# A change to a kernel

A Trainium2 kernel in raw Bass. Each change is traced through the code before it is run; then its result is given, and at the end why.

## The inputs

From the reference program:

~~~python
kernel_name = 'mk_macaron_d1_jaxref_r8_b0f5b7'
~~~

The reference program's inputs, by name, type and shape:

~~~text
L0_attn_x: float32 [16, 256, 128]
L0_attn_W_attn: float32 [128, 384]
L0_attn_b_attn: float32 [384]
L0_attn_W_proj: float32 [128, 128]
L0_attn_b_proj: float32 [128]
L0_ffn_Wg: float32 [16, 128]
L0_ffn_bg: float32 [16]
L0_ffn_Wgu: float32 [16, 128, 256]
L0_ffn_bgu: float32 [16, 256]
L0_ffn_Wd: float32 [16, 128, 128]
L0_ffn_bd: float32 [16, 128]
~~~

## The kernel

This version passes the check below. Parts that the changes do not touch are left out, as marked.

~~~python
from contextlib import ExitStack
import numpy as np
import concourse.bass as bass
from concourse import mybir
F32 = mybir.dt.float32
F32R = mybir.dt.float32r
BF16 = mybir.dt.bfloat16
I32 = mybir.dt.int32
U32 = mybir.dt.uint32
ALU = mybir.AluOpType
ACT = mybir.ActivationFunctionType
AX = mybir.AxisListType
P = 128
B, T, C = 16, 256, 128
N = B * T
NT = N // P
QUAD = 4
NQ = NT // QUAD
EARLY = 2
E, TOPK, F = 16, 2, 128
ROW = C + 1
REGION = N + P
TILES = N * TOPK // P + E
UNROLL = 8
DUOS = UNROLL // 2
TURNS = TILES // UNROLL
ALPHA, LIMIT, EPS = 1.702, 7.0, 1e-5
ROUND = 1.5 * 2.0 ** 23
EW = 2 * F + C
NEG = -1e30
H, D = 16, 8
SCALE = D ** -0.5
GRP = 4
QT = T // P
HALF = P // 2
PARTS = HALF // D
ROWS_V = HALF + D
SLOTS = 4
UNITS = SLOTS * GRP
TURNS_A = B // SLOTS
K_ID, K_TRI = 0, 128
K_E, K_BASE, K_ROW, K_ROW128, K_BASEP = 256, 272, 288, 289, 290
K_U = 291
K_MQ, K_MK = 323, 451
K_SEL = 579
K_EW = K_SEL + GRP * P
K_NUM = K_EW + E
K_NONE = K_NUM + NT * TOPK
K_W = K_NONE + TILES
# ... lines 50 to 72 left out
    def __init__(self, eng, sem):
        self.eng, self.sem, self.count, self.turns = eng, sem, 0, 0
    def mark(self, ins):
        ins.then_inc(self.sem, 1)
        self.count += 1
        return self.count + self.turns
    def wait(self, value=None):
        self.eng.wait_ge(self.sem, self.count + self.turns if value is None else value)
# ... lines 81 to 87 left out
def build_block(nc, x, w_g, b_g, w_gu, w_d, b_gu, b_d, b_attn, b_proj, w_attn, w_proj, konst, out):
    ctx = ExitStack()
    with ctx:
        def sb(name, shape, dt=F32):
            return ctx.enter_context(nc.sbuf_tensor(name, shape, dt))
        def sem(name):
            return ctx.enter_context(nc.semaphore(name))
        banks = ctx.enter_context(nc.psum_tensor("banks", [P, 8, 512], F32))
        bank = [banks[:, i, :] for i in range(8)]
        rows_dram = nc.dram_tensor("rows_by_expert", (P + E * REGION, ROW), F32, kind="Internal").ap()
        stack_dram = [[nc.dram_tensor(f"{n}_by_part{i}", (P, PARTS, QUAD * P), BF16, kind="Internal").ap() for i in range(2)] for n in "qk"]
        results_dram = nc.dram_tensor("results_by_token", ((N * TOPK + TILES * P), C), F32, kind="Internal").ap()
        xs = sb("x_resident", [P, QT + NT, C])
        xr = xs[:, QT:, :]
        kc = sb("konst_sb", [P, K_W])
        ident = kc[:, K_ID:K_ID + P]
# ... lines 104 to 106 left out
        wg = sb("wg", [P, E])
        bg = sb("bg", [P, E])
        w_all = sb("w_experts", [P, E * EW])
        zeros = sb("zeros", [P, ROW])
        NB = E + 1
# ... lines 112 to 117 left out
        rows = vz.rearrange("p a w -> p (a w)")[:, 0:NT * TOPK * ROW].rearrange("p (n k c) -> p n k c", n=NT, k=TOPK)
        st6 = sb("st6", [P, NT, 6])
        mv = sb("mv", [P, NT, 2])
        veps = sb("veps", [P, NT])
        rstd = sb("rstd", [P, NT])
        neghalf = sb("neghalf", [P, NT])
        xnT = sb("xnT", [P, 2, QUAD * P])
        lg = sb("lg", [P, NQ, QUAD, E])
# ... lines 126 to 133 left out
        rank = sb("rank", [P, NQ, QUAD, E])
# ... lines 135 to 151 left out
        xt = sb("xt", [P, UNROLL, ROW])
        goes_to = sb("goes_to", [P, UNROLL], I32)
        xT = sb("xT", [P, 2, 2 * P])
        sig = sb("sig", [P, 2, 2, F])
        upc = sb("upc", [P, 2, 2, F])
        gT = sb("gT", [P, 2, 2 * P])
        ysb = sb("ysb", [P, DUOS, 2, C])
        w_in = sb("w_attn_sb", [P, 3 * C])
        w_out = sb("w_proj_sb", [P, C])
        bqk = sb("bqk", [P, 2])
# ... lines 162 to 180 left out
        rsum = sb("rsum", [P, QT * 2 * P])
        yT = sb("yT", [P, QT * P])
        spare = sb("spare", [P, 1])
        a_yg = sb("yg", [P, QUAD * TOPK, C])
        last_results = vz.rearrange("p a w -> p (a w)")[:, 0:NT * TOPK * C].rearrange("p (n c) -> p n c", n=NT)
        s_const = sem("s_const")
        s_wexp = sem("s_wexp")
# ... lines 188 to 193 left out
        s_veps = sem("s_veps")
        s_rstd = sem("s_rstd")
        s_xn = sem("s_xn")
        s_xnTp = sem("s_xnTp")
        s_xnT = sem("s_xnT")
        s_logit = sem("s_logit")
        s_mask = sem("s_mask")
        s_rank = sem("s_rank")
        s_pos = sem("s_pos")
        s_scat = sem("s_scat")
# ... lines 204 to 226 left out
        s_asetup = sem("s_asetup")
        s_number = sem("s_number")
        s_copy = sem("s_copy")
        a_comb = sem("a_comb")
        a_mid = sem("a_mid")
        a_got = sem("a_got")
        a_veps = sem("a_veps")
# ... lines 234 to 255 left out
        a_x2 = sem("a_x2")
# ... lines 257 to 260 left out
        PAIRS = TILES // 2
# ... lines 262 to 289 left out
        def _(sp):
# ... lines 291 to 311 left out
            for f in range(2):
# ... lines 313 to 325 left out
                    for r in registers(nc, sp, tab[0:1, bass.ds(e * 4 + 2 * TILES, 4)], E * REGION):
                        sp.dma_start(rows_dram[bass.ds(r, P), :], zeros[:, :]).then_inc(s_zero, 16)
                sp.wait_ge(s_zero, 16 * (1 + E * (f + 1)))
                sp.wait_ge(s_scat, 16 * NT * TOPK * (f + 1))
                def rows_of_tiles(turn, u):
                    return registers(nc, sp, tab[0:1, bass.ds(turn * UNROLL + (TILES + u), 4)], E * REGION)
                def load_tile(r, u):
                    sp.dma_start(xt[:, u, :], rows_dram[bass.ds(r, P), :]).then_inc(s_xt[u], 16)
# ... lines 334 to 352 left out
        def _(pool):
# ... lines 354 to 356 left out
            for f in range(2):
                if f == 1:
                    def load_results(x):
                        pool.dma_start(a_yg.rearrange("p (n k) c -> p n (k c)", n=QUAD), results_t[:, bass.ds(x * QUAD, QUAD), :]).then_inc(a_got, 16)
                    def root_and_parts(x):
                        pool.wait_ge(a_veps, x)
                        nc.gpsimd.tensor_tensor(a_rs[:, :], a_ve[:, :], neghalf[:, 0:QUAD], ALU.pow).then_inc(a_rstd, 1)
                        for which in range(2):
                            pool.wait_ge(s_pool, 2)
                            pool.wait_ge(a_rest[which], x)
                            nc.gpsimd.tensor_copy(parts[which][:, 1, :], rest[which][:, :]).then_inc(a_mid, 1)
                            pool.wait_ge(a_mid, x * 2 + (which - 1))
                            nc.gpsimd.tensor_tensor(parts[which][:, 2, :], rest[which][:, :], parts[which][:, 1, :],
                                                    ALU.subtract).then_inc(a_low[which], 1)
# ... lines 371 to 373 left out
                        load_results(x)
                        root_and_parts(x)
                    root_and_parts(B // 2)
                def root(early, lo, hi):
                    pool.wait_ge(s_veps, f * 2 + early + 1)
                    nc.gpsimd.tensor_tensor(rstd[:, lo:hi], veps[:, lo:hi], neghalf[:, lo:hi], ALU.pow).then_inc(s_rstd, 1)
                def scatter(q):
                    pool.wait_ge(s_pos, f * NQ + q + 1)
                    pool.wait_ge(s_copy, f * NQ + q + 1)
                    if q == 0:
                        pool.wait_ge(s_number, 2 + f)
                    for i in range(QUAD):
                        t = QUAD * q + i
                        for k in range(TOPK):
                            c = t * TOPK + k
                            pool.indirect_dma_start(
                                out=rows_dram, out_offset=bass.IndirectOffsetOnAxis(ap=posi[:, c:c + 1], axis=0),
                                in_=rows[:, t, k, :], in_offset=None).then_inc(s_scat, 16)
                root(0, 0, EARLY * QUAD)
                scatter(0)
                root(1, EARLY * QUAD, NT)
                for q in range(1, NQ):
                    scatter(q)
                if f == 0:
                    pool.wait_ge(s_scat, 16 * NT * TOPK)
                    nc.gpsimd.memset(vz[:, :, :], 0.0).then_inc(s_pool, 1)
                    pool.wait_ge(s_pool, 3)
                    nc.gpsimd.memset(vz[:, :, :].rearrange("p a (j w) -> p a j w", j=GRP)[:, :, :, P // 4:P // 4 + D], 1.0).then_inc(s_vz, 1)
# ... lines 402 to 408 left out
                                in_=ysb[:, k, i, :], in_offset=None).then_inc(s_store[k], 16)
                for k in range(DUOS):
                    pool.wait_ge(s_store[k], 32 * TURNS * (f + 1))
        def attention_scalar(act):
            def evac_xT(x):
                act.wait_ge(a_Tp, x + 1)
                nc.scalar.activation(xaT[:, :], bank[7][:, :], ACT.Identity).then_inc(a_xT, 1)
            def high(which, x):
# ... lines 417 to 433 left out
            def evac_sums(b):
                act.wait_ge(a_pv, (b + 1) * GRP)
                act.wait_ge(a_y, b * 2 + 2)
                nc.scalar.activation(ysum[:, :], bank[6][:, :], ACT.Identity).then_inc(a_ysum, 1)
# ... lines 438 to 444 left out
            def unit(t, s):
                t, s = t + s // UNITS, s % UNITS
                steps = Steps(t, s)
                if steps.max_next:
                    evac_max(*after(t, s, 1))
                exp(t, s)
                if steps.q is not None:
                    high(0, steps.q)
                if steps.k is not None:
                    high(1, steps.k)
                if steps.v is not None:
                    evac_v(steps.v, steps.half)
                if steps.x is not None:
                    evac_xT(steps.x)
                if steps.sums is not None:
                    evac_sums(steps.sums)
            attention_loop(act, unit, None)
            evac_sums(B - 1)
        @block.scalar
        def _(act):
            for f in range(2):
                if f == 1:
                    attention_scalar(act)
                for q in range(NQ):
                    act.wait_ge(s_xn, f * NQ + q + 1)
                    nc.scalar.activation(rows[:, QUAD * q:QUAD * q + QUAD, 1, 0:C], rows[:, QUAD * q:QUAD * q + QUAD, 0, 0:C],
                                         ACT.Identity).then_inc(s_copy, 1)
                    act.wait_ge(s_xnTp, f * NQ + q + 1)
                    if q >= 2:
                        act.wait_ge(s_logit, f * NQ + q - 1)
                    nc.scalar.activation(xnT[:, q % 2, :], bank[q % 2][:, :], ACT.Identity).then_inc(s_xnT, 1)
                act.wait_ge(s_mask, (f + 1) * NQ)
                nc.scalar.activation(wts[:, 0, :], gap[:, :], ACT.Sigmoid).then_inc(s_wts, 1)
                nc.scalar.activation(wts[:, 1, :], gap[:, :], ACT.Sigmoid, scale=-1.0).then_inc(s_wts, 1)
                def evac_x(t, k):
                    n = t * DUOS + k + f * PAIRS
                    act.wait_ge(s_xTp, n + 1)
                    nc.scalar.activation(xT[:, k % 2, :], bank[k % 2][:, 0:2 * P], ACT.Identity).then_inc(s_xT, 1)
                def sigmoid(t, k):
                    n = t * DUOS + k + f * PAIRS
                    act.wait_ge(s_gu, n + 1)
                    nc.scalar.activation(sig[:, k % 2, :, :], bank[2 + k % 2][:, :].rearrange("p (n w) -> p n w", n=2)[:, :, 0:F],
                                         ACT.Sigmoid, scale=ALPHA).then_inc(s_sig, 1)
                def evac_g(t, k):
                    n = t * DUOS + k + f * PAIRS
                    act.wait_ge(s_gTp, n + 1)
                    nc.scalar.activation(gT[:, k % 2, :], bank[4 + k % 2][:, 0:2 * P], ACT.Identity).then_inc(s_gT, 1)
                def evac_y(t, k):
                    n = t * DUOS + k + f * PAIRS
                    act.wait_ge(s_y, n + 1)
                    beyond_first(act, s_store[k], (t + f * TURNS) * 32)
                    nc.scalar.activation(ysb[:, k, :, :].rearrange("p n c -> p (n c)"), bank[6 + k % 2][:, 0:2 * P],
                                         ACT.Identity).then_inc(s_ysb[k], 1)
                expert_pipeline(act, evac_x, sigmoid, evac_g, evac_y)
            for k in range(DUOS):
                act.wait_ge(s_store[k], 32 * TURNS * 2)
            for q in range(0, NQ, 2):
                act.dma_start(last_results[:, q * QUAD:(q + 1) * QUAD, :], results_t[:, q * QUAD:(q + 1) * QUAD, :]).then_inc(s_got[q], 16)
        def attention_vector(dve, ch):
            def row(x, i):
                return xr[:, bass.ds(x * QUAD + i, 1), :].rearrange("p a c -> p (a c)")
            def combine(x):
# ... lines 507 to 519 left out
            def stats(x):
                dve.wait_ge(a_comb, x + 1)
                ch.mark(nc.vector.memset(spare[:, :], 0.0))
                for i in range(QUAD):
                    ch.mark(nc.vector.bn_stats(a_st6[:, i, :], row(x, i)))
                settle()
                for i in range(QUAD):
                    ch.mark(nc.vector.bn_aggr(a_mv[:, i, :], a_st6[:, i, :]))
                ch.wait()
                nc.vector.tensor_scalar(a_ve[:, :], a_mv[:, :, 1], EPS, None, ALU.add).then_inc(a_veps, 1)
            def normalise(x):
                dve.wait_ge(a_rstd, x + 1)
                beyond_first(dve, a_Tp, x)
                for i in range(QUAD):
                    last = nc.vector.tensor_scalar(xa[:, i, :], row(x, i), a_mv[:, i, 0:1], a_rs[:, i:i + 1], ALU.subtract, ALU.mult)
                last.then_inc(a_xn, 1)
# ... lines 536 to 577 left out
            def unit(t, s):
                t, s = t + s // UNITS, s % UNITS
                steps = Steps(t, s)
                if steps.scores_next:
                    row_max(*after(t, s, 2))
                if steps.q is not None:
                    split_rest(0, steps.q)
                if steps.k is not None:
                    split_rest(1, steps.k)
                if steps.divide is not None:
                    divide(steps.divide, s % GRP - 1)
                if steps.add is not None:
                    add_attention(steps.add)
                if steps.combine is not None:
                    combine(steps.combine)
                    stats(steps.combine)
                if steps.normalise is not None:
                    normalise(steps.normalise)
            attention_loop(dve, unit, (ch, ATT_CHAIN))
            for half in range(2):
                divide(B - 1, half)
            add_attention(B - 1)
        @block.vector
        def _(dve):
# ... lines 602 to 612 left out
            nc.vector.memset(xs[:, 0:QT, :], 0.0).then_inc(s_asetup, 1)
            nc.vector.tensor_copy(select[:, :, :].rearrange("p a k -> p (a k)"), kc[0:3 * GRP, K_SEL:K_SEL + GRP * P]).then_inc(s_asetup, 1)
            for f in range(2):
                if f == 1:
                    attention_vector(dve, ch)
                nc.vector.tensor_copy(rows[:, :, :, C:ROW].rearrange("p n k a -> p (n k a)"),
                                      kc[:, K_NUM:K_NUM + NT * TOPK]).then_inc(s_number, 1)
                def stats(q):
                    if f == 0:
                        dve.wait_ge(s_x[q], 16)
                    for t in range(QUAD * q, QUAD * q + QUAD):
                        ch.mark(nc.vector.bn_stats(st6[:, t, :], xr[:, t, :]))
                    ch.wait()
                    for t in range(QUAD * q, QUAD * q + QUAD):
                        ch.mark(nc.vector.bn_aggr(mv[:, t, :], st6[:, t, :]))
                def variances(q0, q1):
                    ch.wait()
                    ts = slice(QUAD * q0, QUAD * q1)
                    nc.vector.tensor_scalar(veps[:, ts], mv[:, ts, 1], EPS, None, ALU.add).then_inc(s_veps, 1)
                def normalise(q):
                    dve.wait_ge(s_rstd, f * 2 + (1 if q < EARLY else 2))
                    for t in range(QUAD * q, QUAD * q + QUAD):
                        last = nc.vector.tensor_scalar(rows[:, t, 0, 0:C], xr[:, t, :], mv[:, t, 0:1], rstd[:, t:t + 1],
                                                       ALU.subtract, ALU.mult)
                    last.then_inc(s_xn, 1)
                def top2(q):
                    ts = slice(QUAD * q, QUAD * q + QUAD)
                    dve.wait_ge(s_logit, f * NQ + q + 1)
                    ch.mark(nc.vector.tensor_tensor(lg[:, q, :, :], bank[2 + q % 2][:, 0:QUAD * E].rearrange("p (n e) -> p n e", n=QUAD),
                                                    bg[:, :].unsqueeze(1).to_broadcast([P, QUAD, E]), ALU.add))
                    ch.wait()
                    for i in range(QUAD):
                        ch.mark(nc.vector.max(mx[:, QUAD * q + i, :], lg[:, q, i, :]))
                    ch.wait()
                    for i in range(QUAD):
                        ch.mark(nc.vector.max_index(mi[:, QUAD * q + i, :], mx[:, QUAD * q + i, :], lg[:, q, i, :]))
                    ch.mark(nc.vector.tensor_tensor(gap[:, ts], mx[:, ts, 0], mx[:, ts, 1], ALU.subtract))
                    ch.wait()
                    ch.mark(nc.vector.tensor_copy(mif[:, ts, :], mi[:, ts, 0:TOPK]))
                    ch.wait()
                    ch.mark(nc.vector.tensor_tensor(
                        oh[:, ts, :, :].rearrange("p n k e -> p (n k) e"),
                        kc[:, K_E:K_E + E].unsqueeze(1).to_broadcast([P, QUAD * TOPK, E]),
                        mif[:, ts, :].rearrange("p n k -> p (n k)").unsqueeze(2).to_broadcast([P, QUAD * TOPK, E]), ALU.is_equal))
                    ch.wait()
                    ch.mark(nc.vector.tensor_tensor(mask[:, ts, :], oh[:, ts, 0, :], oh[:, ts, 1, :], ALU.add))
                    ch.wait()
                    ch.mark(nc.vector.tensor_reduce(msum[:, q, :], mask[:, ts, :].rearrange("p n e -> p e n"), AX.X, ALU.add))
                    ch.wait()
                    nc.vector.tensor_tensor(macc[:, q + 1, :], macc[:, q, :], msum[:, q, :], ALU.add).then_inc(s_mask, 1)
                def positions(q):
                    dve.wait_ge(s_rank, f * NQ + q + 1)
                    ch.mark(nc.vector.tensor_tensor(rank[:, q, :, :], bank[4 + q % 2][:, 0:QUAD * E].rearrange("p (n e) -> p n e", n=QUAD),
                                                    kc[:, K_BASE:K_BASE + E].unsqueeze(1).to_broadcast([P, QUAD, E]), ALU.add))
                    ch.wait()
                    for k in range(TOPK):
                        ch.mark(nc.vector.tensor_tensor(
                            rsel[:, q, :, :].rearrange("p (n k) e -> p n k e", k=TOPK)[:, :, k, :],
                            oh[:, QUAD * q:QUAD * q + QUAD, k, :], rank[:, q, :, :], ALU.mult))
                    ch.wait()
                    cs = slice(QUAD * TOPK * q, QUAD * TOPK * (q + 1))
                    ch.mark(nc.vector.tensor_reduce(posf[:, cs], rsel[:, q, :, :], AX.X, ALU.add))
                    ch.wait()
                    nc.vector.tensor_copy(posi[:, cs], posf[:, cs]).then_inc(s_pos, 1)
                def split_biases():
                    dve.wait_ge(s_bias3, 80)
                    ch.mark(nc.vector.tensor_copy(bias_hi[:, :], bias_in[:, :]))
                    ch.wait()
                    ch.mark(nc.vector.tensor_tensor(bias_in[:, :], bias_in[:, :], bias_hi[:, :], ALU.subtract))
                    ch.wait()
                    ch.mark(nc.vector.tensor_copy(bias_mid[:, :], bias_in[:, :]))
                    ch.wait()
                    ch.mark(nc.vector.tensor_tensor(bias_in[:, :], bias_in[:, :], bias_mid[:, :], ALU.subtract))
                    ch.wait()
                    nc.vector.tensor_copy(bias_lo[:, :], bias_in[:, :]).then_inc(s_setup, 1)
                for q in range(EARLY):
                    stats(q)
                variances(0, EARLY)
                stats(EARLY)
                normalise(0)
                stats(EARLY + 1)
                for q in range(NQ):
                    if q == 1:
                        for r in range(EARLY + 2, NQ):
                            stats(r)
                        variances(EARLY, NQ)
                    if q < NQ - 1:
                        normalise(q + 1)
                    top2(q)
                    positions(q)
                    if f == 0 and q == 2:
                        split_biases()
                dve.wait_ge(s_count, f + 1)
                ch.mark(nc.vector.tensor_scalar(cnt[:, :], bank[6][0:E, 0:P], 1.0 / P, (P - 1.0) / P - 0.5 + 0.5 / P, ALU.mult, ALU.add))
                ch.wait()
# ... lines 708 to 754 left out
                for q in range(NQ):
                    dve.wait_ge(s_got[q], 16)
                    for k in range(TOPK):
# ... lines 758 to 762 left out
                        if k < TOPK - 1:
                            ch.wait()
                    ins.then_inc(s_comb, 1)
        def attention_tensor(pe):
            pe.wait_ge(s_watt, 64)
            pe.wait_ge(s_asetup, 5)
            def rows_T(x):
                pe.wait_ge(a_xn, x + 1)
                for i in range(QUAD):
                    last = nc.tensor.transpose(bank[7][:, i * P:(i + 1) * P], xa[:, i, :], ident)
                last.then_inc(a_Tp, 1)
            def project(which, x):
                if which == 0:
                    pe.wait_ge(a_xT, x + 1)
                nc.tensor.matmul(bank[7][:, :], w_in[:, which * C:(which + 1) * C], xaT[:, :], start=True, stop=True).then_inc(a_made[which], 1)
# ... lines 778 to 838 left out
            def weigh_values(t, s):
                n, v, j = t * UNITS + s, s // GRP, s % GRP
                pe.wait_ge(a_exp, n + 1)
                if j == 0:
                    pe.wait_ge(a_ysum, t * SLOTS + (v + 1))
                    if v % 2 == 0:
                        pe.wait_ge(a_vs, t * 2 + (v // 2 + 1))
                for g in range(GRP):
                    r, c = g % 2 * HALF, g // 2 * T
                    for kt in range(QT):
                        of_head = vz[:, (v * QT + kt) * GRP + g, j * HALF:(j + 1) * HALF]
                        w = pT[:, s % 2, g * T:(g + 1) * T] if kt == 0 else pT[:, s % 2, GRP * T + g * P:GRP * T + (g + 1) * P]
                        last = nc.tensor.matmul(bank[6][r:r + HALF, c + kt * P:c + T], of_head, w,
                                                start=j == 0 and g < 2 and kt == 0, stop=j == GRP - 1 and g >= 2 and kt == 1)
                last.then_inc(a_pv, 1)
            def project_out(b):
                pe.wait_ge(a_y, b * 2 + 4)
                for i in range(QT):
                    o = bank[7][:, i * C:(i + 1) * C]
                    nc.tensor.matmul(o, ones[0:3, :], bias3[:, E * EW + C:E * EW + 2 * C], start=True, stop=False)
                    last = nc.tensor.matmul(o, yT[:, i * P:(i + 1) * P], w_out[:, :], start=False, stop=True)
                last.then_inc(a_proj, 1)
# ... lines 861 to 872 left out
            def bank7_read(t, s):
                steps = Steps(t, s)
                for step, sem_read in ((steps.q, a_rest[0]), (steps.k, a_rest[1]), (steps.v, a_vs), (steps.x, a_xT)):
                    if step is not None:
                        pe.wait_ge(sem_read, step + 1)
                if steps.project is not None:
                    pe.wait_ge(a_x2, steps.project + 2)
            def unit(t, s):
                t0, s0 = t, s
                t, s = t + s // UNITS, s % UNITS
                n = t * UNITS + s
                steps = Steps(t, s)
                if steps.scores_next:
                    scores(*after(t, s, 2))
                if steps.max_next:
                    if s0 > 0:
                        bank7_read(*after(t0, s0 - 1, 0))
                    else:
                        pe.wait_ge(a_mT, 1)
                    max_T(*after(t, s, 1))
                weights(t, s)
                if steps.max_next:
                    pe.wait_ge(a_mT, n + 2)
                elif s0 > 0:
                    bank7_read(*after(t0, s0 - 1, 0))
                if steps.q is not None:
                    project(0, steps.q)
                if steps.k is not None:
                    project(1, steps.k)
                if steps.v is not None:
                    values(steps.v)
                if steps.x is not None:
                    rows_T(steps.x)
                if steps.project is not None:
                    project_out(steps.project)
                if s0 > 0:
                    weigh_values(*after(t0, s0 - 1, 0))
            attention_loop(pe, unit, None)
            weigh_values(TURNS_A - 1, UNITS - 1)
            bank7_read(TURNS_A - 1, UNITS - 1)
            project_out(B - 1)
        @block.tensor
        def _(pe):
            pe.wait_ge(s_const, 48)
            for f in range(2):
                if f == 1:
                    attention_tensor(pe)
                def transpose_logits(q):
                    pe.wait_ge(s_xn, f * NQ + q + 1)
                    if q >= 2:
                        pe.wait_ge(s_xnT, f * NQ + q - 1)
                    for i in range(QUAD):
                        last = nc.tensor.transpose(bank[q % 2][:, i * P:(i + 1) * P], rows[:, QUAD * q + i, 0, 0:C], ident)
                    last.then_inc(s_xnTp, 1)
                    pe.wait_ge(s_xnT, f * NQ + q + 1)
                    if q >= 2:
                        pe.wait_ge(s_mask, f * NQ + q - 1)
                    for i in range(QUAD):
                        last = nc.tensor.matmul(bank[2 + q % 2][:, i * E:(i + 1) * E], xnT[:, q % 2, i * P:(i + 1) * P], wg[:, :],
                                                start=True, stop=True)
                    last.then_inc(s_logit, 1)
                def ranks(q):
                    if q == 0 and f == 0:
                        pe.wait_ge(s_setup, 1)
                    pe.wait_ge(s_mask, f * NQ + q + 1)
                    if q >= 2:
                        pe.wait_ge(s_pos, f * NQ + q - 1)
                    o = bank[4 + q % 2][:, 0:QUAD * E]
                    nc.tensor.matmul(o, tri[:, :], mask[:, QUAD * q:QUAD * q + QUAD, :].rearrange("p n e -> p (n e)"), start=True, stop=False)
                    for i in range(QUAD - 1):
                        n = QUAD - 1 - i
                        nc.tensor.matmul(o[:, (i + 1) * E:].rearrange("p (n e) -> p n e", n=n), ones[:, :],
                                         mask[:, QUAD * q + i, :].unsqueeze(1).to_broadcast([P, n, E]), start=False, stop=False)
                    nc.tensor.matmul(o.rearrange("p (n e) -> p n e", n=QUAD), ones[:, :],
                                     macc[:, q, :].unsqueeze(1).to_broadcast([P, QUAD, E]), start=False, stop=True).then_inc(s_rank, 1)
                for q in range(NQ + 1):
                    if q < NQ:
                        transpose_logits(q)
                    if q >= 1:
                        ranks(q - 1)
                nc.tensor.matmul(bank[6][0:E, 0:P], macc[:, NQ, :], ones[:, :], start=True, stop=True).then_inc(s_count, 1)
                pe.wait_ge(s_ntile, f + 1)
                nc.tensor.matmul(bank[7][:, 0:2 * E], ntile[:, :], utri[:, :], start=True, stop=True).then_inc(s_cum, 1)
# ... lines 956 to 1004 left out
        last = isinstance(t, int) and t == TURNS_A - 1
# ... lines 1006 to 1032 left out
def after(t, s, ahead):
    return t + (s + ahead) // UNITS, (s + ahead) % UNITS
def attention_loop(eng, unit, chain):
    unit(0, 0)
    with eng.Fori(0, TURNS_A - 1) as t:
        if chain:
            chain[0].begin(t, chain[1])
        for s in range(1, UNITS + 1):
            unit(t, s)
    if chain:
        chain[0].end(TURNS_A - 1)
    for s in range(1, UNITS):
        unit(TURNS_A - 1, s)
ATT_CHAIN = 116
def registers(nc, eng, table, most):
    return nc.values_load_multi_w_load_instructions(table, engines=[eng.engine], min_val=0, max_val=most,
                                                    skip_runtime_bounds_check_because="the table is made on the chip")[1]
def beyond_first(eng, sem, value):
    if not isinstance(value, int) or value > 0:
        eng.wait_ge(sem, value)
# ... lines 1053 to 1070 left out
_OUT = (B, T, C)
def kernel(**inputs):
# ... lines 1073 to 1091 left out
    for name, a in parts.items():
        arrays[f"in_{name}"] = np.ascontiguousarray(a)
        aps[name] = nc.dram_tensor(f"in_{name}", a.shape, mybir.dt.from_np(a.dtype), kind="ExternalInput").ap()
    out = nc.dram_tensor("out", (N, C), F32, kind="ExternalOutput").ap()
# ... lines 1096 to 1099 left out
~~~

## The check

Each version is built for the chip and then run in the instruction-level simulator with its race detector on. The run must end, and the outputs must be finite and agree with the reference within bounds. A version can fail by a data race, a semaphore race, a deadlock, NaN or inf, wrong values, a read of memory that it has not written, or a refusal by the build. The simulator fills memory that was never written with NaN and refuses most reads of bytes that still belong to an earlier tile.

## Change 1, to the kernel above

~~~diff
--- before.py
+++ after.py
@@ -17,6 +17,7 @@
 QUAD = 4
 NQ = NT // QUAD
 EARLY = 2
+MERGED = NQ - 2
 E, TOPK, F = 16, 2, 128
 ROW = C + 1
 REGION = N + P
@@ -155,7 +156,8 @@
         sig = sb("sig", [P, 2, 2, F])
         upc = sb("upc", [P, 2, 2, F])
         gT = sb("gT", [P, 2, 2 * P])
-        ysb = sb("ysb", [P, DUOS, 2, C])
+        ysb_rows = sb("ysb", [P, QUAD * TOPK * ROW])
+        ysb = ysb_rows[:, 0:UNROLL * C].rearrange("p (k i c) -> p k i c", k=DUOS, i=2)
         w_in = sb("w_attn_sb", [P, 3 * C])
         w_out = sb("w_proj_sb", [P, C])
         bqk = sb("bqk", [P, 2])
@@ -181,7 +183,26 @@
         rsum = sb("rsum", [P, QT * 2 * P])
         yT = sb("yT", [P, QT * P])
         spare = sb("spare", [P, 1])
-        a_yg = sb("yg", [P, QUAD * TOPK, C])
+        yg_rows = sb("yg", [P, QUAD * TOPK, ROW])
+        a_yg = yg_rows.rearrange("p n c -> p (n c)")[:, 0:QUAD * TOPK * C].rearrange("p (n c) -> p n c", c=C)
+        row_bufs = [buf.rearrange("p (n k) c -> p n k c", k=TOPK) for buf in (xt, yg_rows, sb("row_buf", [P, QUAD * TOPK, ROW]))]
+        row_bufs.append(ysb_rows.rearrange("p (n k c) -> p n k c", n=QUAD, k=TOPK))
+        BUFS = len(row_bufs)
+        def merged(f, q):
+            return f == 1 and q < MERGED
+        def rows_of(f, q):
+            return row_bufs[q % BUFS] if merged(f, q) else rows[:, QUAD * q:QUAD * q + QUAD, :, :]
+        def xnT_of(f, q):
+            return xT.rearrange("p a c -> p (a c)") if merged(f, q) else xnT[:, q % 2, :]
+        def logits_bank(f, q):
+            return bank[7][:, 0:QUAD * E] if merged(f, q) else bank[2 + q % 2][:, 0:QUAD * E]
+        def ranks_bank(f, q):
+            return bank[7][:, QUAD * E:2 * QUAD * E] if merged(f, q) else bank[4 + q % 2][:, 0:QUAD * E]
+        def router_step(s, unit_of_first):
+            q, odd = divmod(s - unit_of_first, 2)
+            return q if not odd and 0 <= q < MERGED else None
+        def read_until(s):
+            return sum(2 * q + first <= s for q in range(MERGED) for first in (3, 5))
         last_results = vz.rearrange("p a w -> p (a w)")[:, 0:NT * TOPK * C].rearrange("p (n c) -> p n c", n=NT)
         s_const = sem("s_const")
         s_wexp = sem("s_wexp")
@@ -227,6 +248,8 @@
         s_asetup = sem("s_asetup")
         s_number = sem("s_number")
         s_copy = sem("s_copy")
+        s_read = sem("s_read")
+        s_buf = [sem(f"s_buf{i}") for i in range(4)]
         a_comb = sem("a_comb")
         a_mid = sem("a_mid")
         a_got = sem("a_got")
@@ -326,7 +349,10 @@
                     for r in registers(nc, sp, tab[0:1, bass.ds(e * 4 + 2 * TILES, 4)], E * REGION):
                         sp.dma_start(rows_dram[bass.ds(r, P), :], zeros[:, :]).then_inc(s_zero, 16)
                 sp.wait_ge(s_zero, 16 * (1 + E * (f + 1)))
-                sp.wait_ge(s_scat, 16 * NT * TOPK * (f + 1))
+                sp.wait_ge(s_scat, 16 * TOPK * (NT + f * (NT - MERGED * QUAD)))
+                if f == 1:
+                    for i, done in enumerate(s_buf):
+                        sp.wait_ge(done, 16 * QUAD * TOPK * len(range(i, MERGED, BUFS)))
                 def rows_of_tiles(turn, u):
                     return registers(nc, sp, tab[0:1, bass.ds(turn * UNROLL + (TILES + u), 4)], E * REGION)
                 def load_tile(r, u):
@@ -374,26 +400,33 @@
                         load_results(x)
                         root_and_parts(x)
                     root_and_parts(B // 2)
-                def root(early, lo, hi):
-                    pool.wait_ge(s_veps, f * 2 + early + 1)
-                    nc.gpsimd.tensor_tensor(rstd[:, lo:hi], veps[:, lo:hi], neghalf[:, lo:hi], ALU.pow).then_inc(s_rstd, 1)
+                def root(group, lo, hi):
+                    pool.wait_ge(s_veps, f * 2 + group + 1)
+                    ts = slice(lo * QUAD, hi * QUAD)
+                    nc.gpsimd.tensor_tensor(rstd[:, ts], veps[:, ts], neghalf[:, ts], ALU.pow).then_inc(s_rstd, 1)
                 def scatter(q):
                     pool.wait_ge(s_pos, f * NQ + q + 1)
                     pool.wait_ge(s_copy, f * NQ + q + 1)
-                    if q == 0:
-                        pool.wait_ge(s_number, 2 + f)
                     for i in range(QUAD):
-                        t = QUAD * q + i
                         for k in range(TOPK):
-                            c = t * TOPK + k
+                            c = (QUAD * q + i) * TOPK + k
                             pool.indirect_dma_start(
                                 out=rows_dram, out_offset=bass.IndirectOffsetOnAxis(ap=posi[:, c:c + 1], axis=0),
-                                in_=rows[:, t, k, :], in_offset=None).then_inc(s_scat, 16)
-                root(0, 0, EARLY * QUAD)
-                scatter(0)
-                root(1, EARLY * QUAD, NT)
-                for q in range(1, NQ):
-                    scatter(q)
+                                in_=rows_of(f, q)[:, i, k, :], in_offset=None).then_inc(s_buf[q % BUFS] if merged(f, q) else s_scat, 16)
+                if f == 0:
+                    root(0, 0, EARLY)
+                    scatter(0)
+                    root(1, EARLY, NQ)
+                    for q in range(1, NQ):
+                        scatter(q)
+                else:
+                    for group in range(MERGED // 2):
+                        root(group, 2 * group, 2 * group + 2)
+                    for q in range(MERGED - 1):
+                        scatter(q)
+                    root(MERGED // 2, MERGED, NQ)
+                    for q in range(MERGED - 1, NQ):
+                        scatter(q)
                 if f == 0:
                     pool.wait_ge(s_scat, 16 * NT * TOPK)
                     nc.gpsimd.memset(vz[:, :, :], 0.0).then_inc(s_pool, 1)
@@ -409,7 +442,7 @@
                                 in_=ysb[:, k, i, :], in_offset=None).then_inc(s_store[k], 16)
                 for k in range(DUOS):
                     pool.wait_ge(s_store[k], 32 * TURNS * (f + 1))
-        def attention_scalar(act):
+        def attention_scalar(act, router):
             def evac_xT(x):
                 act.wait_ge(a_Tp, x + 1)
                 nc.scalar.activation(xaT[:, :], bank[7][:, :], ACT.Identity).then_inc(a_xT, 1)
@@ -458,21 +491,33 @@
                     evac_xT(steps.x)
                 if steps.sums is not None:
                     evac_sums(steps.sums)
+                router(t, s)
             attention_loop(act, unit, None)
             evac_sums(B - 1)
         @block.scalar
         def _(act):
             for f in range(2):
+                def copy_rows(q):
+                    act.wait_ge(s_xn, f * NQ + q + 1)
+                    nc.scalar.activation(rows_of(f, q)[:, :, 1, 0:C], rows_of(f, q)[:, :, 0, 0:C], ACT.Identity).then_inc(s_copy, 1)
+                def evac_xn(q):
+                    act.wait_ge(s_xnTp, f * NQ + q + 1)
+                    if merged(f, q):
+                        act.wait_ge(s_logit, f * NQ + q)
+                    elif q >= 2:
+                        act.wait_ge(s_logit, f * NQ + q - 1)
+                    nc.scalar.activation(xnT_of(f, q), bank[7] if merged(f, q) else bank[q % 2], ACT.Identity).then_inc(s_xnT, 1)
+                def router(t, s):
+                    if isinstance(t, int) and t == TURNS_A - 1:
+                        if router_step(s, 3) is not None:
+                            copy_rows(router_step(s, 3))
+                        if router_step(s, 2) is not None:
+                            evac_xn(router_step(s, 2))
                 if f == 1:
-                    attention_scalar(act)
-                for q in range(NQ):
-                    act.wait_ge(s_xn, f * NQ + q + 1)
-                    nc.scalar.activation(rows[:, QUAD * q:QUAD * q + QUAD, 1, 0:C], rows[:, QUAD * q:QUAD * q + QUAD, 0, 0:C],
-                                         ACT.Identity).then_inc(s_copy, 1)
-                    act.wait_ge(s_xnTp, f * NQ + q + 1)
-                    if q >= 2:
-                        act.wait_ge(s_logit, f * NQ + q - 1)
-                    nc.scalar.activation(xnT[:, q % 2, :], bank[q % 2][:, :], ACT.Identity).then_inc(s_xnT, 1)
+                    attention_scalar(act, router)
+                for q in range(f * MERGED, NQ):
+                    copy_rows(q)
+                    evac_xn(q)
                 act.wait_ge(s_mask, (f + 1) * NQ)
                 nc.scalar.activation(wts[:, 0, :], gap[:, :], ACT.Sigmoid).then_inc(s_wts, 1)
                 nc.scalar.activation(wts[:, 1, :], gap[:, :], ACT.Sigmoid, scale=-1.0).then_inc(s_wts, 1)
@@ -500,7 +545,7 @@
                 act.wait_ge(s_store[k], 32 * TURNS * 2)
             for q in range(0, NQ, 2):
                 act.dma_start(last_results[:, q * QUAD:(q + 1) * QUAD, :], results_t[:, q * QUAD:(q + 1) * QUAD, :]).then_inc(s_got[q], 16)
-        def attention_vector(dve, ch):
+        def attention_vector(dve, ch, router):
             def row(x, i):
                 return xr[:, bass.ds(x * QUAD + i, 1), :].rearrange("p a c -> p (a c)")
             def combine(x):
@@ -578,6 +623,7 @@
             def unit(t, s):
                 t, s = t + s // UNITS, s % UNITS
                 steps = Steps(t, s)
+                router(t, s, True)
                 if steps.scores_next:
                     row_max(*after(t, s, 2))
                 if steps.q is not None:
@@ -593,6 +639,7 @@
                     stats(steps.combine)
                 if steps.normalise is not None:
                     normalise(steps.normalise)
+                router(t, s, False)
             attention_loop(dve, unit, (ch, ATT_CHAIN))
             for half in range(2):
                 divide(B - 1, half)
@@ -613,13 +660,11 @@
             nc.vector.memset(xs[:, 0:QT, :], 0.0).then_inc(s_asetup, 1)
             nc.vector.tensor_copy(select[:, :, :].rearrange("p a k -> p (a k)"), kc[0:3 * GRP, K_SEL:K_SEL + GRP * P]).then_inc(s_asetup, 1)
             for f in range(2):
-                if f == 1:
-                    attention_vector(dve, ch)
-                nc.vector.tensor_copy(rows[:, :, :, C:ROW].rearrange("p n k a -> p (n k a)"),
-                                      kc[:, K_NUM:K_NUM + NT * TOPK]).then_inc(s_number, 1)
                 def stats(q):
                     if f == 0:
                         dve.wait_ge(s_x[q], 16)
+                    else:
+                        dve.wait_ge(a_x2, 2 * q + 3)
                     for t in range(QUAD * q, QUAD * q + QUAD):
                         ch.mark(nc.vector.bn_stats(st6[:, t, :], xr[:, t, :]))
                     ch.wait()
@@ -630,17 +675,34 @@
                     ts = slice(QUAD * q0, QUAD * q1)
                     nc.vector.tensor_scalar(veps[:, ts], mv[:, ts, 1], EPS, None, ALU.add).then_inc(s_veps, 1)
                 def normalise(q):
-                    dve.wait_ge(s_rstd, f * 2 + (1 if q < EARLY else 2))
+                    if merged(f, q) and q >= BUFS:
+                        dve.wait_ge(s_buf[q % BUFS], 16 * QUAD * TOPK * (q // BUFS))
+                    nc.vector.tensor_copy(rows_of(f, q)[:, :, :, C], kc[:, K_NUM + q * QUAD * TOPK:K_NUM + (q + 1) * QUAD * TOPK].rearrange(
+                        "p (n k) -> p n k", k=TOPK)).then_inc(s_number, 1)
+                    dve.wait_ge(s_rstd, q // 2 + 3 if f == 1 else 1 if q < EARLY else 2)
                     for t in range(QUAD * q, QUAD * q + QUAD):
-                        last = nc.vector.tensor_scalar(rows[:, t, 0, 0:C], xr[:, t, :], mv[:, t, 0:1], rstd[:, t:t + 1],
+                        last = nc.vector.tensor_scalar(rows_of(f, q)[:, t - QUAD * q, 0, 0:C], xr[:, t, :], mv[:, t, 0:1], rstd[:, t:t + 1],
                                                        ALU.subtract, ALU.mult)
                     last.then_inc(s_xn, 1)
+                reads = {}
+                def read(q, what, ins):
+                    if merged(f, q):
+                        ins.then_inc(s_read, 1)
+                        reads[what, q] = len(reads) + 1
+                    else:
+                        ch.mark(ins)
+                def after_read(q, what):
+                    if merged(f, q):
+                        dve.wait_ge(s_read, reads[what, q])
+                    else:
+                        ch.wait()
+                def read_logits(q):
+                    dve.wait_ge(s_logit, f * NQ + q + 1)
+                    read(q, "logits", nc.vector.tensor_tensor(lg[:, q, :, :], logits_bank(f, q).rearrange("p (n e) -> p n e", n=QUAD),
+                                                              bg[:, :].unsqueeze(1).to_broadcast([P, QUAD, E]), ALU.add))
                 def top2(q):
                     ts = slice(QUAD * q, QUAD * q + QUAD)
-                    dve.wait_ge(s_logit, f * NQ + q + 1)
-                    ch.mark(nc.vector.tensor_tensor(lg[:, q, :, :], bank[2 + q % 2][:, 0:QUAD * E].rearrange("p (n e) -> p n e", n=QUAD),
-                                                    bg[:, :].unsqueeze(1).to_broadcast([P, QUAD, E]), ALU.add))
-                    ch.wait()
+                    after_read(q, "logits")
                     for i in range(QUAD):
                         ch.mark(nc.vector.max(mx[:, QUAD * q + i, :], lg[:, q, i, :]))
                     ch.wait()
@@ -660,11 +722,12 @@
                     ch.mark(nc.vector.tensor_reduce(msum[:, q, :], mask[:, ts, :].rearrange("p n e -> p e n"), AX.X, ALU.add))
                     ch.wait()
                     nc.vector.tensor_tensor(macc[:, q + 1, :], macc[:, q, :], msum[:, q, :], ALU.add).then_inc(s_mask, 1)
+                def read_ranks(q):
+                    dve.wait_ge(s_rank, f * NQ + q + 1)
+                    read(q, "ranks", nc.vector.tensor_tensor(rank[:, q, :, :], ranks_bank(f, q).rearrange("p (n e) -> p n e", n=QUAD),
+                                                             kc[:, K_BASE:K_BASE + E].unsqueeze(1).to_broadcast([P, QUAD, E]), ALU.add))
                 def positions(q):
-                    dve.wait_ge(s_rank, f * NQ + q + 1)
-                    ch.mark(nc.vector.tensor_tensor(rank[:, q, :, :], bank[4 + q % 2][:, 0:QUAD * E].rearrange("p (n e) -> p n e", n=QUAD),
-                                                    kc[:, K_BASE:K_BASE + E].unsqueeze(1).to_broadcast([P, QUAD, E]), ALU.add))
-                    ch.wait()
+                    after_read(q, "ranks")
                     for k in range(TOPK):
                         ch.mark(nc.vector.tensor_tensor(
                             rsel[:, q, :, :].rearrange("p (n k) e -> p n k e", k=TOPK)[:, :, k, :],
@@ -685,23 +748,58 @@
                     ch.mark(nc.vector.tensor_tensor(bias_in[:, :], bias_in[:, :], bias_mid[:, :], ALU.subtract))
                     ch.wait()
                     nc.vector.tensor_copy(bias_lo[:, :], bias_in[:, :]).then_inc(s_setup, 1)
-                for q in range(EARLY):
-                    stats(q)
-                variances(0, EARLY)
-                stats(EARLY)
-                normalise(0)
-                stats(EARLY + 1)
-                for q in range(NQ):
-                    if q == 1:
-                        for r in range(EARLY + 2, NQ):
-                            stats(r)
-                        variances(EARLY, NQ)
-                    if q < NQ - 1:
-                        normalise(q + 1)
-                    top2(q)
-                    positions(q)
-                    if f == 0 and q == 2:
-                        split_biases()
+                def router(t, s, before):
+                    if not isinstance(t, int) or t < TURNS_A - 1:
+                        return
+                    if before:
+                        if router_step(s, 2) is not None:
+                            normalise(router_step(s, 2))
+                        return
+                    if s % 2 == 1 and s < MERGED:
+                        for q in (s - 1, s):
+                            stats(q)
+                        variances(s - 1, s + 1)
+                    if router_step(s, 4) is not None:
+                        top2(router_step(s, 4))
+                    if router_step(s, 6) is not None:
+                        positions(router_step(s, 6))
+                    if router_step(s, 3) is not None:
+                        read_logits(router_step(s, 3))
+                    if router_step(s, 5) is not None:
+                        read_ranks(router_step(s, 5))
+                if f == 0:
+                    for q in range(EARLY):
+                        stats(q)
+                    variances(0, EARLY)
+                    stats(EARLY)
+                    normalise(0)
+                    stats(EARLY + 1)
+                    for q in range(NQ):
+                        if q == 1:
+                            for r in range(EARLY + 2, NQ):
+                                stats(r)
+                            variances(EARLY, NQ)
+                        if q < NQ - 1:
+                            normalise(q + 1)
+                        read_logits(q)
+                        top2(q)
+                        read_ranks(q)
+                        positions(q)
+                        if q == 2:
+                            split_biases()
+                else:
+                    attention_vector(dve, ch, router)
+                    for q in range(MERGED, NQ):
+                        stats(q)
+                    variances(MERGED, NQ)
+                    positions(MERGED - 1)
+                    for q in range(MERGED, NQ):
+                        normalise(q)
+                    for q in range(MERGED, NQ):
+                        read_logits(q)
+                        top2(q)
+                        read_ranks(q)
+                        positions(q)
                 dve.wait_ge(s_count, f + 1)
                 ch.mark(nc.vector.tensor_scalar(cnt[:, :], bank[6][0:E, 0:P], 1.0 / P, (P - 1.0) / P - 0.5 + 0.5 / P, ALU.mult, ALU.add))
                 ch.wait()
@@ -763,7 +861,7 @@
                         if k < TOPK - 1:
                             ch.wait()
                     ins.then_inc(s_comb, 1)
-        def attention_tensor(pe):
+        def attention_tensor(pe, router):
             pe.wait_ge(s_watt, 64)
             pe.wait_ge(s_asetup, 5)
             def rows_T(x):
@@ -877,6 +975,15 @@
                         pe.wait_ge(sem_read, step + 1)
                 if steps.project is not None:
                     pe.wait_ge(a_x2, steps.project + 2)
+            def last_turn(t):
+                return isinstance(t, int) and t == TURNS_A - 1
+            def bank7_free(t, s):
+                if last_turn(t) and router_step(s, 2) is not None:
+                    pe.wait_ge(s_xnT, NQ + router_step(s, 2) + 1)
+                elif last_turn(t) and (router_step(s, 3) is not None or router_step(s, 5) is not None):
+                    pe.wait_ge(s_read, read_until(s))
+                else:
+                    bank7_read(t, s)
             def unit(t, s):
                 t0, s0 = t, s
                 t, s = t + s // UNITS, s % UNITS
@@ -886,7 +993,7 @@
                     scores(*after(t, s, 2))
                 if steps.max_next:
                     if s0 > 0:
-                        bank7_read(*after(t0, s0 - 1, 0))
+                        bank7_free(*after(t0, s0 - 1, 0))
                     else:
                         pe.wait_ge(a_mT, 1)
                     max_T(*after(t, s, 1))
@@ -894,7 +1001,7 @@
                 if steps.max_next:
                     pe.wait_ge(a_mT, n + 2)
                 elif s0 > 0:
-                    bank7_read(*after(t0, s0 - 1, 0))
+                    bank7_free(*after(t0, s0 - 1, 0))
                 if steps.q is not None:
                     project(0, steps.q)
                 if steps.k is not None:
@@ -907,28 +1014,31 @@
                     project_out(steps.project)
                 if s0 > 0:
                     weigh_values(*after(t0, s0 - 1, 0))
+                if last_turn(t) and any(router_step(s, first) is not None for first in (2, 3, 5)):
+                    bank7_read(t, s)
+                    router(s)
             attention_loop(pe, unit, None)
             weigh_values(TURNS_A - 1, UNITS - 1)
-            bank7_read(TURNS_A - 1, UNITS - 1)
+            bank7_free(TURNS_A - 1, UNITS - 1)
             project_out(B - 1)
         @block.tensor
         def _(pe):
             pe.wait_ge(s_const, 48)
             for f in range(2):
-                if f == 1:
-                    attention_tensor(pe)
-                def transpose_logits(q):
+                def transposes(q):
                     pe.wait_ge(s_xn, f * NQ + q + 1)
                     if q >= 2:
                         pe.wait_ge(s_xnT, f * NQ + q - 1)
+                    to = bank[7] if merged(f, q) else bank[q % 2]
                     for i in range(QUAD):
-                        last = nc.tensor.transpose(bank[q % 2][:, i * P:(i + 1) * P], rows[:, QUAD * q + i, 0, 0:C], ident)
+                        last = nc.tensor.transpose(to[:, i * P:(i + 1) * P], rows_of(f, q)[:, i, 0, 0:C], ident)
                     last.then_inc(s_xnTp, 1)
+                def logits(q):
                     pe.wait_ge(s_xnT, f * NQ + q + 1)
                     if q >= 2:
                         pe.wait_ge(s_mask, f * NQ + q - 1)
                     for i in range(QUAD):
-                        last = nc.tensor.matmul(bank[2 + q % 2][:, i * E:(i + 1) * E], xnT[:, q % 2, i * P:(i + 1) * P], wg[:, :],
+                        last = nc.tensor.matmul(logits_bank(f, q)[:, i * E:(i + 1) * E], xnT_of(f, q)[:, i * P:(i + 1) * P], wg[:, :],
                                                 start=True, stop=True)
                     last.then_inc(s_logit, 1)
                 def ranks(q):
@@ -937,7 +1047,7 @@
                     pe.wait_ge(s_mask, f * NQ + q + 1)
                     if q >= 2:
                         pe.wait_ge(s_pos, f * NQ + q - 1)
-                    o = bank[4 + q % 2][:, 0:QUAD * E]
+                    o = ranks_bank(f, q)
                     nc.tensor.matmul(o, tri[:, :], mask[:, QUAD * q:QUAD * q + QUAD, :].rearrange("p n e -> p (n e)"), start=True, stop=False)
                     for i in range(QUAD - 1):
                         n = QUAD - 1 - i
@@ -945,10 +1055,20 @@
                                          mask[:, QUAD * q + i, :].unsqueeze(1).to_broadcast([P, n, E]), start=False, stop=False)
                     nc.tensor.matmul(o.rearrange("p (n e) -> p n e", n=QUAD), ones[:, :],
                                      macc[:, q, :].unsqueeze(1).to_broadcast([P, QUAD, E]), start=False, stop=True).then_inc(s_rank, 1)
-                for q in range(NQ + 1):
+                def router(s):
+                    if router_step(s, 2) is not None:
+                        transposes(router_step(s, 2))
+                    if router_step(s, 3) is not None:
+                        logits(router_step(s, 3))
+                    if router_step(s, 5) is not None:
+                        ranks(router_step(s, 5))
+                if f == 1:
+                    attention_tensor(pe, router)
+                for q in range(f * MERGED, NQ + 1):
                     if q < NQ:
-                        transpose_logits(q)
-                    if q >= 1:
+                        transposes(q)
+                        logits(q)
+                    if q > f * MERGED:
                         ranks(q - 1)
                 nc.tensor.matmul(bank[6][0:E, 0:P], macc[:, NQ, :], ones[:, :], start=True, stop=True).then_inc(s_count, 1)
                 pe.wait_ge(s_ntile, f + 1)
~~~

### Trace

1. Diff order.
 - `MERGED = NQ - 2` = 6.
 - `ysb` becomes a view of a [P, 1032] tensor, and `yg` grows to [P, 8, 129].
 - `row_bufs` = xt, yg, a new `row_buf`, and ysb rows.
 - The helpers choose `bank[7]` and `xT` for merged quads.
 - New semaphores are `s_read` and `s_buf[0..3]`.
 - SP waits on `s_scat` and `s_buf`.
 - Pool roots are grouped and scatters use `s_buf`.
 - ACT, DVE and PE get a `router` inside the last attention turn.
 - DVE's number copy moves into `normalise`, and reads of logits and ranks are split off.
 - PE gets `bank7_free`, and the final router loops start at `f * MERGED`.

2. Scatter counts. Unmerged f=0 gives 16·2·32 = 1024 on `s_scat`. For f=1, quads 6 and 7 add 256, for 1280. The new wait is 16·2·(32 + 32 − 24) = 1280. `s_buf` takes 128 per quad: index 0 gets q=0,4 (256), index 1 gets q=1,5 (256), and 2 and 3 get 128 each. `len(range(i, 6, 4))` is 2, 2, 1, 1. The counts agree.

3. Buffer reuse. `normalise(4)` waits `s_buf[0]` ≥ 128. Scatter 4 cannot be issued until `normalise(4)` finishes, so only scatter 0 can meet that wait. `normalise(5)` with `s_buf[1]` is alike. The full 16 per DMA is required, as the Trainium skill's DMA page asks. SP's reload of `xt` follows its waits at 256 and 128, so no row is overwritten before it is sent.

4. Roots. f=0 leaves `s_veps` = 2 and `s_rstd` = 2. In f=1 variances come at s=1, 3, 5 and after attention, giving 3, 4, 5, 6. Pool waits `2 + group + 1` = 3, 4, 5, then 6. `normalise` waits `q // 2 + 3` = 3, 3, 4, 4, 5, 5, 6, 6. Pool does scatters 0..4 before root 3, and DVE's `normalise(5)` needs only root 2. No cycle appears in these lines. Whether Pool has left `root_and_parts(B // 2)` by then depends on the body of `Steps`, which is left out.

5. Number column. Does removing `pool.wait_ge(s_number, 2 + f)` expose column C? The copy precedes the quad's tensor_scalars on DVE, a strict FIFO engine. The last one raises `s_xn`, ACT waits for it before `s_copy`, and Pool waits for `s_copy`. Shapes: `[:, :, :, C]` is [P, 4, 2] and the kc slice of 8 is viewed as [P, 4, 2]. The chain through `s_xn` covers the data.

6. Residual input. `stats(q)` waits `a_x2` ≥ 2q+3. `project_out` reuse waits `project + 2`, so batch b is complete at b+2, and a quad's second batch 2q+1 gives 2q+3. The values match. For q=5 this is 13, batch 11, asked at s=5 of the last turn. The position of `steps.add` is left out.

7. Router timetable in the last turn. Transposes run at s=2, 4, ..., 12, logits at s=3, 5, ..., 13, and ranks at s=5, 7, ..., 15. DVE's `top2` is at 4..14 and `positions` at 6..14 for q 0..4; `positions(5)` is called after attention. `reads` becomes logits0=1, logits1=2, ranks0=3, logits2=4, ranks1=5. `read_until(3)` = 1, `read_until(5)` = 3, `read_until(15)` = 12. These equal the reads issued by the end of each step, so the next `max_T` is held off from bank 7 correctly.

8. Transposed rows. `xT` viewed as [P, 512] is written by ACT from bank 7 after `s_xnTp`. ACT also waits `s_logit` ≥ NQ+q, so the logits of q−1 have read `xT`. PE waits `s_xnT` before the logits. Writer and reader are ordered.

9. Bank 7 within one odd step. `logits_bank` is `bank[7][:, 0:64]` and `ranks_bank` is `bank[7][:, 64:128]`. At s=5 PE runs `logits(1)`, whose last matmul does `then_inc(s_logit, 1)`, giving 8+2 = 10. Next in PE order is `ranks(0)`, five matmuls into columns 64..127 of the same bank, on all 128 partitions.

10. DVE at s=5 runs `read_logits(1)`: `dve.wait_ge(s_logit, f * NQ + q + 1)` = 10, then a tensor_tensor reads bank 7 columns 0..63. Does anything keep `ranks(0)` off until this read ends? `ranks(0)` waits `s_mask` ≥ 9, which `top2(0)` gave at DVE's s=4, before the read was even issued. The `q >= 2` wait is absent for q=0. No `s_read` wait stands between `logits(router_step(s, 3))` and `ranks(router_step(s, 5))`.

11. Middle trip, s=9: PE does `logits(3)` and then `ranks(2)`. `ranks(2)` waits `s_mask` ≥ 11, from `top2(2)` at s=8, and `s_pos` ≥ 9, from `positions(0)` at s=6. Both are already met. `read_logits(3)` is released by `s_logit` = 12 while PE starts `ranks(2)`. At s=15 only ranks run, so that step is clean. The pattern holds at s=5, 7, 9, 11 and 13.

12. Would disjoint columns help? The Trainium skill's PSUM page says that TensorE writing and VectorE reading one bank × quadrant together is a collision even at disjoint columns, and that guards must be by bank. The previous router used banks 2/3 for logits and 4/5 for ranks, so this pair never met in one bank. The question stays open, with no line closing it.

13. Accumulation bits. `logits` groups are single start-stop matmuls, and `ranks` opens and closes its group without another start between, so cleared bits harm no sum.

14. Space grows by about 4.2 KB per partition; the total cannot be formed. Chain counting in the loop is unchanged, as `router` returns for a symbolic t.

15. Weighing. Counts, buffers and read numbering hold. The fault found is the unordered PE `ranks` write against DVE's `read_logits` in bank 7, five times in the last turn, with both released at nearly the same moment. A stall from the hidden `Steps` positions is possible but not shown. The forecast is a PSUM bank conflict.

Verdict before the run: it fails with a data race (chance of passing: 36 in 100).

### Result

The version failed with a data race.

~~~text
PsumBankConflict: PSUM bank conflict (core 0): DVE READ(banks) and the earlier PE WRITE(banks) both use PSUM bank 7, partitions 0-31, and nothing orders them: the earlier instruction is PE instruction #3171 and engine DVE is only synchronized with PE instructions through #3166.
Prior Instruction I-6390 :  PE Matmult out=[dt.float32@banks_set+3648:[[4096, 128], [1, 64]]] in=[dt.bfloat16@macc_set:[[144, 128], [0, 4], [1, 16]], dt.bfloat16@ones_set:[[128, 128], [1, 128]]] start_tensor_calc=False stop_tensor_calc=True tile_size=(128, 128) tile_position=(0, 0)  update:S[s_rank]++1
Current Instruction I-3423 : DVE TensorTensor wait:S[s_logit]>=10 out=[dt.float32@lg_set+64:[[512, 128], [1, 64]]] in=[dt.float32@banks_set+3584:[[4096, 128], [1, 64]], dt.float32@bg_set:[[16, 128], [0, 4], [1, 16]]] op=AluOpType.add  update:S[s_read]++1
~~~

## Trying a fix

Step 10 found this fault: DVE I-3423, waiting for `s_logit` >= 10, is `read_logits(1)`; PE I-6390, raising `s_rank`, ends `ranks(0)`. Before a merged read, DVE must also have `s_rank` >= `f * NQ + q`. That one wait covers all five steps, and `read_ranks(q - 1)` already needs it next.

~~~diff
--- before.py
+++ after.py
@@ -698,4 +698,6 @@
                         ch.wait()
                 def read_logits(q):
+                    if merged(f, q):
+                        dve.wait_ge(s_rank, f * NQ + q)
                     dve.wait_ge(s_logit, f * NQ + q + 1)
                     read(q, "logits", nc.vector.tensor_tensor(lg[:, q, :, :], logits_bank(f, q).rearrange("p (n e) -> p n e", n=QUAD),
~~~

For `q` = 1 to 5, the wait puts both PE groups before both DVE reads; `bank7_free` then holds later writes until `s_read` counts both. `ranks(q - 1)` needs only earlier `top2` and `positions` calls, so no cycle is added, and for `q` = 0 the count 8 is already met. No space or chain count moves. The left-out `Steps` positions and buffer lifetimes remain the chief risk. Chance of passing: 83 in 100.

The patched version passed the check.

The passing run bears out `s_rank` as the missing order and shows no hidden fault or stall; the patched version was not run on a chip. The patch cures the fault without excess order. It gives up only the overlap of `read_logits` with `ranks(q - 1)`. "DVE must also have `s_rank`" is too strong: a PE wait on `s_read` before `ranks` would order the pair too.

## Why change 1 failed

The rule is that two engines' accesses to the same 32-partition quadrant of one PSUM bank must be ordered, even at disjoint columns. The message reports the pair for bank 7, partitions 0-31, and the Trainium skill's PSUM page states the rule per bank and quadrant. The old code kept logits in banks 2/3 and ranks in banks 4/5, so the writes of `ranks(q - 1)` and the read in `read_logits(q)` never shared a bank.

A chip could be harmed: that page reports an error status and wrong data when such accesses overlap. Whether they overlap here was not run.

The trace in hindsight. Steps 9 and 10 decided it, and step 12 supplied the bank rule. Step 10 left the ordering as a question and step 12 kept it open; the result settles it at s=5. The repeats in step 11, at s=7, 9, 11 and 13, were not reached by the failing run, but the same wait covers them in the patched version. Steps 4 and 6 rested on the left-out body of `Steps`; the patched version, with the same placements, shows no stall in the simulator.

To carry over. When products that had separate PSUM banks are moved into one bank, check every read by one engine against every write by the other in the same bank and quadrant, not only against the writes of the columns it reads. Each such pair needs an order, in either direction: the read waits for the write, or the write waits for the read.
